# A change to a kernel

A Trainium2 kernel in Tile for eight cores. Each change is traced through the code before it is run; then its result is given, and at the end why.

## The inputs

From the reference program:

~~~python
kernel_name = 'mk_xattn_ffn_d1_seqx_r8_581a45'
~~~

The reference program's inputs, by name, type and shape, before any split over the cores:

~~~text
x: bfloat16 [16, 128, 256]
ctx_2048: bfloat16 [16, 128, 256]
L0_xattn_theta_w: bfloat16 [64, 128]
L0_xattn_theta_b: bfloat16 [64]
L0_xattn_phi_w: bfloat16 [64, 128]
L0_xattn_phi_b: bfloat16 [64]
L0_xattn_g_w: bfloat16 [64, 128]
L0_xattn_g_b: bfloat16 [64]
L0_xattn_ln_gamma: bfloat16 [64, 256]
L0_xattn_ln_beta: bfloat16 [64, 256]
L0_xattn_out_w: bfloat16 [128, 64]
L0_xattn_out_b: bfloat16 [128]
L0_ffn_Wg: bfloat16 [16, 256]
L0_ffn_W1: bfloat16 [16, 176, 256]
L0_ffn_W3: bfloat16 [16, 176, 256]
L0_ffn_W2: bfloat16 [16, 256, 176]
L0_ffn_Ws1: bfloat16 [352, 256]
L0_ffn_Ws3: bfloat16 [352, 256]
L0_ffn_Ws2: bfloat16 [256, 352]
~~~

## The kernel

This version passes the check below. Lines that stand in the diff are not repeated here, as marked.

~~~python
import concourse.bass as bass
import concourse.tile as tile
from concourse import mybir
from concourse.masks import make_identity
BF = mybir.dt.bfloat16
F32 = mybir.dt.float32
F32R = mybir.dt.float32r
# ... lines 8 to 392 stand in the diff
~~~

## The check

Each version is built for the chip and then run in the instruction-level simulator with its race detector on. The run must end, and the outputs must be finite and agree with the reference within bounds. A version can fail by a data race, a semaphore race, a deadlock, NaN or inf, wrong values, a read of memory that it has not written, or a refusal by the build. The simulator fills memory that was never written with NaN and refuses most reads of bytes that still belong to an earlier tile. Tile gives a tile its slot at its first write; tiles of one tag take their slots in the order in which the code first writes them, while other ready work may be reordered; a deadlock over slots is found when the kernel is built.

## Change 1, to the kernel above

~~~diff
--- before.py
+++ after.py
@@ -8,385 +8,437 @@
 ALU = mybir.AluOpType
 ACT = mybir.ActivationFunctionType
 AX = mybir.AxisListType
+ET = mybir.EngineType
 RG = [list(range(8))]
 EPS = 1e-5
 NE = 16
 INTER = 176
 SH = 352
+SHP = 384
 HALF = 8 * INTER
 def input_shard_spec():
     c8 = ("core_a", "core_b", "hbm")
     return {"x": (c8, None, None), "ctx_2048": (c8, None, None)}
 def kernel(tc, ins, outs):
     nc = tc.nc
-    out = outs[0]
     W = {k.replace("L0_", ""): v for k, v in ins.items()}
+    order = {ET.PE, ET.Activation, ET.DVE, ET.Pool, ET.SP}
     with tc.tile_pool(name="c", bufs=1) as cp, tc.tile_pool(name="w", bufs=2) as wp, tc.tile_pool(
         name="m", bufs=6
-    ) as mp, tc.tile_pool(name="ps", bufs=6, space=bass.MemoryType.PSUM) as pp, tc.tile_pool(
-        name="py", bufs=2, space=bass.MemoryType.PSUM
-    ) as yp:
-        def ps(shape, dt, name):
-            return pp.tile(shape, dt, name=name, tag="ps")
-        xt = cp.tile([128, 2, 256], BF, name="xt")
-        ct = cp.tile([128, 2, 256], BF, name="ct")
-        nc.sync.dma_start(out=xt[:], in_=W["x"].rearrange("b p t -> p b t"))
-        nc.scalar.dma_start(out=ct[:], in_=W["ctx_2048"].rearrange("b p t -> p b t"))
-        phT_b = cp.tile([128, 64], BF, name="phT_b")
-        thT_b = cp.tile([128, 64], BF, name="thT_b")
-        gT_b = cp.tile([128, 64], BF, name="gT_b")
-        nc.sync.dma_start_transpose(out=phT_b[:], in_=W["xattn_phi_w"][:, :])
-        nc.sync.dma_start_transpose(out=thT_b[:], in_=W["xattn_theta_w"][:, :])
-        nc.sync.dma_start_transpose(out=gT_b[:], in_=W["xattn_g_w"][:, :])
-        gb_bc = cp.tile([128, 64], BF, name="gb_bc")
-        thb = cp.tile([64, 1], BF, name="thb")
-        outb = cp.tile([128, 1], BF, name="outb")
-        ow_n = cp.tile([128, 64], BF, name="ow_n")
-        nc.gpsimd.dma_start(out=thb[:], in_=W["xattn_theta_b"][:].unsqueeze(1))
-        nc.gpsimd.dma_start(out=gb_bc[:], in_=W["xattn_g_b"][:].unsqueeze(0).to_broadcast([128, 64]))
-        nc.gpsimd.dma_start(out=outb[:], in_=W["xattn_out_b"][:].unsqueeze(1))
-        nc.gpsimd.dma_start(out=ow_n[:], in_=W["xattn_out_w"][:, :])
-        W2n = cp.tile([128, NE, 2, INTER], BF, name="W2n")
-        w2src = W["ffn_W2"].rearrange("e (p r) i -> p e (r i)", r=2)
+    ) as mp, tc.tile_pool(name="ps", bufs=8, space=bass.MemoryType.PSUM) as pp, tc.manual_schedule(engines=order):
+        body(nc, tc, W, outs[0], cp, wp, mp, pp)
+def body(nc, tc, W, out, cp, wp, mp, pp):
+    v, s, g, pe = nc.vector, nc.scalar, nc.gpsimd, nc.tensor
+    def ps(shape, dt, name):
+        return pp.tile(shape, dt, name=name, tag="ps")
+    xt = cp.tile([128, 2, 256], BF, name="xt")
+    ct = cp.tile([128, 2, 256], BF, name="ct")
+    nat = cp.tile([128, 3, 128], BF, name="nat")
+    v.memset(nat[64:128], 0.0)
+    thb = cp.tile([128, 1], BF, name="thb")
+    v.memset(thb[64:128], 0.0)
+    nc.sync.dma_start(out=xt[:], in_=W["x"].rearrange("b p t -> p b t"))
+    nc.scalar.dma_start(out=ct[:], in_=W["ctx_2048"].rearrange("b p t -> p b t"))
+    for i, n in enumerate(("theta_w", "phi_w", "g_w")):
+        nc.scalar.dma_start(out=nat[0:64, i], in_=W["xattn_" + n][:, :])
+    s.preload_act_table_set("natural_log_exp_and_others")
+    ident = cp.tile([128, 128], BF, name="ident")
+    make_identity(nc, ident[:])
+    gb_bc = cp.tile([128, 64], BF, name="gb_bc")
+    outb = cp.tile([128, 1], BF, name="outb")
+    ow_n = cp.tile([128, 64], BF, name="ow_n")
+    gam = cp.tile([64, 256], BF, name="gam")
+    bet = cp.tile([64, 256], BF, name="bet")
+    Wg_n = cp.tile([16, 256], BF, name="Wg_n")
+    g.dma_start(out=thb[0:64], in_=W["xattn_theta_b"][:].unsqueeze(1))
+    g.dma_start(out=gb_bc[:], in_=W["xattn_g_b"][:].unsqueeze(0).to_broadcast([128, 64]))
+    g.dma_start(out=ow_n[:], in_=W["xattn_out_w"][:, :])
+    g.dma_start(out=outb[:], in_=W["xattn_out_b"][:].unsqueeze(1))
+    g.dma_start(out=Wg_n[:], in_=W["ffn_Wg"][:, :])
+    g.dma_start(out=gam[:], in_=W["xattn_ln_gamma"][:, :])
+    g.dma_start(out=bet[:], in_=W["xattn_ln_beta"][:, :])
+    W2n = cp.tile([128, NE, 2, INTER], BF, name="W2n")
+    w2src = W["ffn_W2"].rearrange("e (p r) i -> p e (r i)", r=2)
+    for h in range(2):
+        s.dma_start(
+            out=W2n[:, 8 * h : 8 * h + 8].rearrange("p e r i -> p e (r i)"), in_=w2src[:, 8 * h : 8 * h + 8]
+        )
+    Ws2n = cp.tile([128, 2, SH], BF, name="Ws2n")
+    s.dma_start(out=Ws2n[:].rearrange("p r i -> p (r i)"), in_=W["ffn_Ws2"].rearrange("(p r) i -> p (r i)", r=2))
+    Ws1T = cp.tile([128, 2, SHP], BF, name="Ws1T")
+    Ws3T = cp.tile([128, 2, SHP], BF, name="Ws3T")
+    for t, n in ((Ws1T, "ffn_Ws1"), (Ws3T, "ffn_Ws3")):
+        v.memset(t[:, :, SH:SHP], 0.0)
+        nc.sync.dma_start_transpose(out=t[:, :, 0:SH], in_=W[n][:, :])
+    W1T = cp.tile([128, 2, NE * INTER], BF, name="W1T")
+    W3T = cp.tile([128, 2, NE * INTER], BF, name="W3T")
+    for h in range(2):
+        for t, n in ((W1T, "ffn_W1"), (W3T, "ffn_W3")):
+            nc.sync.dma_start_transpose(
+                out=t[:, :, h * HALF : (h + 1) * HALF],
+                in_=W[n].rearrange("e i d -> (e i) d")[h * HALF : (h + 1) * HALF, :],
+            )
+    epsb = cp.tile([128, 1], F32, name="epsb")
+    v.memset(epsb[:], EPS)
+    avg = cp.tile([128, 128], F32, name="avg")
+    v.memset(avg[:], 1.0 / 128.0)
+    gm8 = [cp.tile([128, 8], F32, name=f"gm8_{b}") for b in range(2)]
+    gx = [cp.tile([128, 2, 66], F32R, name=f"gx{b}") for b in range(2)]
+    for b in range(2):
+        v.memset(gm8[b][:], -1.0)
+        v.memset(gx[b][:, :, 64:66].bitcast(F32), 1.0)
+    identf = cp.tile([128, 128], F32, name="identf")
+    v.tensor_copy(identf[:], ident[:])
+    def rstd(var_ap, name, n, scale=1.0):
+        ln = wp.tile([128, n], F32, name=name + "_l")
+        s.activation(out=ln[:], in_=var_ap, func=ACT.Ln, bias=epsb[:], scale=scale)
+        r = wp.tile([128, n], F32, name=name + "_r")
+        s.activation(out=r[:], in_=ln[:], func=ACT.Exp, scale=-0.5)
+        return r
+    W2T = cp.tile([128, 22, 256], BF, name="W2T")
+    Ws2T = cp.tile([128, 3, 256], BF, name="Ws2T")
+    W2r = cp.tile([128, 2, NE, INTER], BF, name="W2r")
+    def w2_relay(q):
+        v.tensor_copy(W2r[:, :, 4 * q : 4 * q + 4].rearrange("p r e i -> p e r i"), W2n[:, 4 * q : 4 * q + 4])
+    def w2_chunk(h, j0):
+        nj = min(2, 11 - j0)
+        tp = ps([128, 2, 2, 128], BF, "w2p")
+        for jj in range(nj):
+            for r in range(2):
+                src = W2r[:, r, 8 * h : 8 * h + 8].rearrange("p e i -> p (e i)")[:, j0 + jj : HALF : 11]
+                pe.transpose(tp[:, jj, r], src, ident[:])
+        s.copy(
+            W2T[:, 11 * h + j0 : 11 * h + j0 + nj].rearrange("i j (p r) -> i j r p", r=2),
+            tp[:, 0:nj],
+        )
+    def ws2_chunk(j0, nj):
+        n = 128 if j0 == 0 else 96
+        tp = ps([128, 2, 2, 128], BF, "ws2p")
+        for jj in range(nj):
+            for r in range(2):
+                pe.transpose(tp[0:n, jj, r], Ws2n[:, r, 128 * (j0 + jj) : 128 * (j0 + jj) + n], ident[:])
+        s.copy(Ws2T[0:n, j0 : j0 + nj].rearrange("i j (p r) -> i j r p", r=2), tp[0:n, 0:nj])
+    fill = [lambda h=h, j=j: w2_chunk(h, j) for h in range(2) for j in range(0, 11, 2)]
+    fill += [lambda: ws2_chunk(0, 2), lambda: ws2_chunk(2, 1)]
+    def filler(n=1):
+        for _ in range(n):
+            if fill:
+                fill.pop(0)()
+    thbp = cp.tile([128, 1], F32, name="thbp")
+    thT = cp.tile([128, 128], BF, name="thT")
+    phT = cp.tile([128, 128], F32R, name="phT")
+    gT = cp.tile([128, 64], F32R, name="gT")
+    wtp = ps([128, 3, 128], BF, "wtp")
+    for i in range(3):
+        pe.transpose(wtp[:, i], nat[:, i], ident[:])
+    s.copy(thT[:], wtp[:, 0])
+    s.copy(phT[:], wtp[:, 1])
+    s.copy(gT[:], wtp[:, 2, 0:64])
+    st1 = cp.tile([128, 2, 6], F32, name="st1")
+    mv1 = cp.tile([128, 2, 2], F32, name="mv1")
+    S = [{}, {}]
+    for b in range(2):
+        v.bn_stats(out=st1[:, b], in_=xt[:, b])
+        v.bn_aggr(out=mv1[:, b], in_=st1[:, b])
+        S[b]["r1"] = rstd(mv1[:, b, 1:2], "ln1", 1)
+        if b == 0:
+            v.tensor_copy(thbp[:], thb[:])
+    xc = cp.tile([128, 2, 256], F32, name="xc")
+    g.tensor_tensor(out=xc[:], in0=xt[:], in1=ct[:], op=ALU.add)
+    g.tensor_scalar(out=xc[:], in0=xc[:], scalar1=outb[:], scalar2=None, op0=ALU.add)
+    def a_theta(b):
+        d = S[b]
+        thp = ps([128, 256], F32, "thp")
+        pe.matmul(thp[:], thT[:], ct[:, b], start=True, stop=True)
+        d["th"] = wp.tile([128, 256], F32R, name="th")
+        s.activation(out=d["th"][:], in_=thp[:], func=ACT.Identity, bias=thbp[:])
+    def a_xn(b):
+        d = S[b]
+        d["xn"] = wp.tile([128, 256], F32R, name="xn")
+        v.tensor_scalar(
+            out=d["xn"][:], in0=xt[:, b], scalar1=mv1[:, b, 0:1], scalar2=d["r1"][:], op0=ALU.subtract, op1=ALU.mult
+        )
+    def a_phi(b):
+        d = S[b]
+        php = ps([128, 256], F32, "php")
+        pe.matmul(php[:], phT[:], d["xn"][:], start=True, stop=True)
+        d["ph"] = wp.tile([128, 256], F32R, name="ph")
+        v.tensor_copy(d["ph"][:], php[:])
+        d["gp"] = ps([128, 2, 64], F32, "gp")
+        for k in range(2):
+            pe.matmul(d["gp"][:, k], d["xn"][:, k * 128 : k * 128 + 128], gT[:], start=True, stop=True)
+    def a_scores(b):
+        d = S[b]
+        sc = ps([128, 2, 256], F32, "sc")
+        for t in range(2):
+            pe.matmul(sc[:, t], d["th"][:, t * 128 : t * 128 + 128], d["ph"][:], start=True, stop=True)
+        d["negm"] = wp.tile([128, 2], BF, name="negm")
+        v.tensor_reduce(out=d["negm"][:], in_=sc[:], axis=AX.X, op=ALU.max, negate=True)
+        v.tensor_tensor(
+            out=gx[b][:, :, 0:64], in0=d["gp"][:], in1=gb_bc[:].unsqueeze(1).to_broadcast([128, 2, 64]), op=ALU.add
+        )
+        sT = d["sT"] = ps([128, 2, 256], F32, "sT")
+        for k in range(2):
+            pe.matmul(
+                sT[:, k], d["ph"][:, k * 128 : k * 128 + 128], d["th"][:], start=(k == 0), stop=False,
+                skip_group_check=True,
+            )
+    def a_exp(b):
+        d = S[b]
+        sT = d["sT"]
+        for k in range(2):
+            for t in range(2):
+                pe.matmul(
+                    sT[:, k, t * 128 : t * 128 + 128],
+                    d["negm"][:, t : t + 1].to_broadcast([128, 128]),
+                    ident[:],
+                    start=False,
+                    stop=(k == 1 and t == 1),
+                    skip_group_check=True,
+                )
+        d["ex"] = wp.tile([128, 2, 256], F32R, name="ex")
+        s.activation(out=d["ex"][:], in_=sT[:], func=ACT.Exp)
+    def a_tx(b):
+        d = S[b]
+        tp = ps([128, 2, 66], F32, "tp")
+        for t in range(2):
+            for k in range(2):
+                pe.matmul(
+                    tp[:, t], d["ex"][:, k, t * 128 : t * 128 + 128], gx[b][:, k], start=(k == 0), stop=(k == 1)
+                )
+        ri = wp.tile([128, 2], F32, name="ri")
+        v.reciprocal(ri[:], tp[:, :, 64])
+        tx = d["tx"] = wp.tile([128, 2, 64], F32, name="tx")
+        v.tensor_tensor(
+            out=tx[:], in0=tp[:, :, 0:64], in1=ri[:].unsqueeze(2).to_broadcast([128, 2, 64]), op=ALU.mult
+        )
+        d["hp"] = ps([64, 256], F32, "hp")
+        for t in range(2):
+            pe.transpose(d["hp"][:, t * 128 : t * 128 + 128], tx[:, t], identf[:])
+    def a_lnh(b):
+        d = S[b]
+        st = wp.tile([128, 6], F32, name="st")
+        mv = wp.tile([128, 2], F32, name="mv")
+        v.bn_stats(out=st[:], in_=d["tx"][:].rearrange("p a l -> p (a l)"))
+        v.bn_aggr(out=mv[:], in_=st[:])
+        v.scalar_tensor_tensor(
+            out=mv[:, 1:2], in0=mv[:, 0:1], scalar=mv[:, 0:1], in1=mv[:, 1:2], op0=ALU.mult, op1=ALU.add
+        )
+        d["mvp"] = ps([128, 2], F32, "mvp")
+        pe.matmul(d["mvp"][:], avg[:], mv[:], start=True, stop=True)
+    def a_lnh2(b):
+        d = S[b]
+        me = wp.tile([128, 2], F32, name="me")
+        v.tensor_copy(me[:], d["mvp"][:])
+        nv = wp.tile([128, 1], F32, name="nv")
+        v.scalar_tensor_tensor(
+            out=nv[:], in0=me[:, 0:1], scalar=me[:, 0:1], in1=me[:, 1:2], op0=ALU.mult, op1=ALU.subtract
+        )
+        rs = rstd(nv[:], "lnh", 1, scale=-1.0)
+        ha = wp.tile([64, 256], F32, name="ha")
+        v.scalar_tensor_tensor(
+            out=ha[:], in0=d["hp"][:], scalar=me[0:64, 0:1], in1=gam[:], op0=ALU.subtract, op1=ALU.mult
+        )
+        v.scalar_tensor_tensor(out=ha[:], in0=ha[:], scalar=rs[0:64], in1=bet[:], op0=ALU.mult, op1=ALU.add)
+        d["hr"] = wp.tile([64, 256], F32R, name="hr")
+        v.tensor_scalar(out=d["hr"][:], in0=ha[:], scalar1=0.0, scalar2=None, op0=ALU.max)
+    def a_x1(b):
+        d = S[b]
+        wt = ps([128, 256], F32, "wt")
+        pe.matmul(wt[:], owT[:], d["hr"][:], start=True, stop=True)
+        x1 = d["x1"] = cp.tile([128, 256], F32, name=f"x1_{b}")
+        v.tensor_tensor(out=x1[:], in0=wt[:], in1=xc[:, b], op=ALU.add)
+        s2 = wp.tile([128, 6], F32, name="s2")
+        m2 = d["m2"] = wp.tile([128, 2], F32, name="m2")
+        v.bn_stats(out=s2[:], in_=x1[:])
+        v.bn_aggr(out=m2[:], in_=s2[:])
+        d["r2"] = rstd(m2[:, 1:2], "ln2", 1)
+    def a_n2(b):
+        d = S[b]
+        n2 = wp.tile([128, 256], F32, name="n2")
+        v.tensor_scalar(
+            out=n2[:], in0=d["x1"][:], scalar1=d["m2"][:, 0:1], scalar2=d["r2"][:], op0=ALU.subtract, op1=ALU.mult
+        )
+        np_ = ps([128, 2, 128], F32, "np")
+        for k in range(2):
+            pe.transpose(np_[:, k], n2[:, k * 128 : k * 128 + 128], identf[:])
+        d["nr"] = wp.tile([128, 2, 128], F32R, name="nr")
+        s.copy(d["nr"][:], np_[:])
+        d["nb"] = cp.tile([128, 2, 128], BF, name=f"nb{b}")
+        v.tensor_copy(d["nb"][:], np_[:])
+    def r_logits(b):
+        d = S[b]
+        lg = ps([128, NE], F32, "lg")
+        for k in range(2):
+            pe.matmul(lg[:], d["nr"][:, k], WgT[:, k], start=(k == 0), stop=(k == 1))
+        nm = wp.tile([128, 1], F32, name="nm")
+        v.tensor_reduce(out=nm[:], in_=lg[:], axis=AX.X, op=ALU.max, negate=True)
+        e = d["e"] = wp.tile([128, NE], F32, name="e")
+        d["se"] = wp.tile([128, 1], F32, name="se")
+        s.activation(out=e[:], in_=lg[:], func=ACT.Exp, bias=nm[:], accum_out=d["se"][:])
+    def r_pick(b):
+        d = S[b]
+        e = d["e"]
+        g8 = gm8[b]
+        v.tensor_reduce(out=g8[:, 0:4], in_=e[:].rearrange("p (g m) -> p g m", g=4), axis=AX.X, op=ALU.max)
+        gt = wp.tile([128, 8], F32, name="gt")
+        v.max(out=gt[:], in_=g8[:])
+        mk = wp.tile([128, 4, 4], F32, name="mk")
+        v.scalar_tensor_tensor(
+            out=mk[:],
+            in0=g8[:, 0:4].unsqueeze(2).to_broadcast([128, 4, 4]),
+            scalar=gt[:, 1:2],
+            in1=e[:].rearrange("p (g m) -> p g m", g=4),
+            op0=ALU.is_ge,
+            op1=ALU.mult,
+        )
+        mk2 = mk[:].rearrange("p g m -> p (g m)")
+        t8 = wp.tile([128, 8], F32, name="t8")
+        v.max(out=t8[:], in_=mk2)
+        rse = wp.tile([128, 1], F32, name="rse")
+        v.reciprocal(rse[:], d["se"][:])
+        c0 = wp.tile([128, NE], F32, name="c0")
+        v.scalar_tensor_tensor(out=c0[:], in0=mk2, scalar=t8[:, 3:4], in1=mk2, op0=ALU.is_ge, op1=ALU.mult)
+        d["c1"] = wp.tile([128, NE, 16], BF, name="c1")
+        v.tensor_scalar(
+            out=d["c1"][:], in0=c0[:].unsqueeze(2).to_broadcast([128, NE, 16]), scalar1=rse[:], scalar2=None,
+            op0=ALU.mult,
+        )
+    def r_bcast(b):
+        d = S[b]
+        cb = ps([128, 2, 128], F32, "cb")
         for h in range(2):
-            nc.scalar.dma_start(
-                out=W2n[:, 8 * h : 8 * h + 8].rearrange("p e r i -> p e (r i)"), in_=w2src[:, 8 * h : 8 * h + 8]
+            pe.matmul(
+                cb[:, h], d["c1"][:, 8 * h : 8 * h + 8].rearrange("p e q -> p (e q)"), ident[:], start=True, stop=True
             )
-        Ws2n = cp.tile([128, 2, SH], BF, name="Ws2n")
-        nc.scalar.dma_start(
-            out=Ws2n[:].rearrange("p r i -> p (r i)"), in_=W["ffn_Ws2"].rearrange("(p r) i -> p (r i)", r=2)
-        )
-        gamT = cp.tile([128, 2, 64], BF, name="gamT")
-        betT = cp.tile([128, 2, 64], BF, name="betT")
-        WgT_b = cp.tile([128, 2, NE], BF, name="WgT_b")
-        nc.sync.dma_start_transpose(out=gamT[:], in_=W["xattn_ln_gamma"][:, :])
-        nc.sync.dma_start_transpose(out=betT[:], in_=W["xattn_ln_beta"][:, :])
-        nc.sync.dma_start_transpose(out=WgT_b[:], in_=W["ffn_Wg"][:, :])
-        SHP = 384
-        Ws1T = cp.tile([128, 2, SHP], BF, name="Ws1T")
-        Ws3T = cp.tile([128, 2, SHP], BF, name="Ws3T")
-        for t, n in ((Ws1T, "ffn_Ws1"), (Ws3T, "ffn_Ws3")):
-            nc.gpsimd.memset(t[:, :, SH:SHP], 0.0)
-            nc.sync.dma_start_transpose(out=t[:, :, 0:SH], in_=W[n][:, :])
-        W1T = cp.tile([128, 2, NE * INTER], BF, name="W1T")
-        W3T = cp.tile([128, 2, NE * INTER], BF, name="W3T")
-        for h in range(2):
-            for t, n in ((W1T, "ffn_W1"), (W3T, "ffn_W3")):
-                nc.sync.dma_start_transpose(
-                    out=t[:, :, h * HALF : (h + 1) * HALF],
-                    in_=W[n].rearrange("e i d -> (e i) d")[h * HALF : (h + 1) * HALF, :],
-                )
-        ident = cp.tile([128, 128], BF, name="ident")
-        make_identity(nc, ident[:])
-        identf = cp.tile([128, 128], F32, name="identf")
-        nc.gpsimd.tensor_copy(identf[:], ident[:])
-        mhalf = cp.tile([128, 2], F32, name="mhalf")
-        nc.gpsimd.memset(mhalf[:], -0.5)
-        avg = cp.tile([128, 128], F32, name="avg")
-        nc.gpsimd.memset(avg[:], 1.0 / 128.0)
-        gm8 = [cp.tile([128, 8], F32, name=f"gm8_{b}") for b in range(2)]
-        for t in gm8:
-            nc.gpsimd.memset(t[:], -1.0)
-        def rstd_of(var_ap, name, n):
-            ve = wp.tile([128, n], F32, name=name + "_ve")
-            nc.gpsimd.tensor_scalar(out=ve[:], in0=var_ap, scalar1=EPS, scalar2=None, op0=ALU.add)
-            r = wp.tile([128, n], F32, name=name + "_r")
-            nc.gpsimd.tensor_tensor(out=r[:], in0=ve[:], in1=mhalf[:, 0:n], op=ALU.pow)
-            return r
-        st1 = cp.tile([128, 2, 6], F32, name="st1")
-        mv1 = cp.tile([128, 2, 2], F32, name="mv1")
-        for b in range(2):
-            nc.vector.bn_stats(out=st1[:, b], in_=xt[:, b])
-            nc.vector.bn_aggr(out=mv1[:, b], in_=st1[:, b])
-        r1 = rstd_of(mv1[:, :, 1], "ln1", 2)
-        phT = cp.tile([128, 128], F32R, name="phT")
-        nc.gpsimd.memset(phT[:, 64:128].bitcast(F32), 0.0)
-        nc.vector.tensor_copy(phT[:, 0:64], phT_b[:])
-        gT = cp.tile([128, 64], F32R, name="gT")
-        nc.vector.tensor_copy(gT[:], gT_b[:])
-        thT = cp.tile([128, 128], BF, name="thT")
-        nc.gpsimd.memset(thT[:, 64:128], 0.0)
-        nc.gpsimd.tensor_copy(thT[:, 0:64], thT_b[:])
-        thbp = cp.tile([128, 1], F32, name="thbp")
-        nc.gpsimd.memset(thbp[:], 0.0)
-        nc.gpsimd.tensor_copy(thbp[0:64], thb[:])
-        WgT = cp.tile([128, 2, NE], F32R, name="WgT")
-        nc.gpsimd.tensor_copy(WgT[:], WgT_b[:])
-        owT = cp.tile([64, 128], F32R, name="owT")
-        owp = ps([64, 128], BF, "owp")
-        nc.tensor.transpose(owp[:], ow_n[:], ident[:])
-        nc.scalar.copy(owT[:], owp[:])
-        xc = cp.tile([128, 2, 256], F32, name="xc")
-        nc.gpsimd.tensor_tensor(out=xc[:], in0=xt[:], in1=ct[:], op=ALU.add)
-        nc.gpsimd.tensor_scalar(out=xc[:], in0=xc[:], scalar1=outb[:], scalar2=None, op0=ALU.add)
-        gx = []
-        for b in range(2):
-            t = cp.tile([128, 2, 66], F32R, name=f"gx{b}")
-            nc.gpsimd.memset(t[:, :, 64:66].bitcast(F32), 1.0)
-            gx.append(t)
-        x1s, xT = [], []
-        def attn(b):
-            xn = wp.tile([128, 256], F32R, name="xn")
-            nc.vector.tensor_scalar(
-                out=xn[:], in0=xt[:, b], scalar1=mv1[:, b, 0:1], scalar2=r1[:, b : b + 1], op0=ALU.subtract, op1=ALU.mult
-            )
-            thp = ps([128, 256], F32, "thp")
-            nc.tensor.matmul(thp[:], thT[:], ct[:, b], start=True, stop=True)
-            th = wp.tile([128, 256], F32R, name="th")
-            nc.scalar.activation(out=th[:], in_=thp[:], func=ACT.Identity, bias=thbp[:])
-            php = ps([128, 256], F32, "php")
-            nc.tensor.matmul(php[:], phT[:], xn[:], start=True, stop=True)
-            ph = wp.tile([128, 256], F32R, name="ph")
-            nc.vector.tensor_copy(ph[:], php[:])
-            gp = ps([128, 2, 64], F32, "gp")
-            for s in range(2):
-                nc.tensor.matmul(gp[:, s], xn[:, s * 128 : s * 128 + 128], gT[:], start=True, stop=True)
-            sc = ps([128, 2, 256], F32, "sc")
-            for t in range(2):
-                nc.tensor.matmul(sc[:, t], th[:, t * 128 : t * 128 + 128], ph[:], start=True, stop=True)
-            negm = wp.tile([128, 2], BF, name="negm")
-            nc.vector.tensor_reduce(out=negm[:], in_=sc[:], axis=AX.X, op=ALU.max, negate=True)
-            nc.vector.tensor_tensor(
-                out=gx[b][:, :, 0:64], in0=gp[:], in1=gb_bc[:].unsqueeze(1).to_broadcast([128, 2, 64]), op=ALU.add
-            )
-            sT = ps([128, 2, 256], F32, "sT")
-            for s in range(2):
-                nc.tensor.matmul(
-                    sT[:, s], ph[:, s * 128 : s * 128 + 128], th[:], start=(s == 0), stop=False, skip_group_check=True
-                )
-            for s in range(2):
-                for t in range(2):
-                    nc.tensor.matmul(
-                        sT[:, s, t * 128 : t * 128 + 128],
-                        negm[:, t : t + 1].to_broadcast([128, 128]),
-                        ident[:],
-                        start=False,
-                        stop=(s == 1 and t == 1),
-                        skip_group_check=True,
+        d["cw"] = cp.tile([128, 2, 128], BF, name=f"cw{b}")
+        v.tensor_copy(d["cw"][:], cb[:])
+    def lhs1(wt, k, tl):
+        kind, i = tl
+        if kind == "s":
+            return wt[:, k, 128 * i : 128 * i + 128]
+        h, j = divmod(i, 11)
+        return wt[:, k, h * HALF + j : (h + 1) * HALF : 11]
+    gs = [("s", 0), ("s", 1), ("s", 2)]
+    gr = [[("r", 11 * h + a + q) for q in range(n)] for h in range(2) for a, n in ((0, 4), (4, 4), (8, 3))]
+    def moe_l1(b, grp):
+        nb = S[b]["nb"]
+        p1 = ps([128, 4, 128], F32, "p1")
+        p3 = ps([128, 4, 128], F32, "p3")
+        for pt, wa, wb in ((p1, W1T, Ws1T), (p3, W3T, Ws3T)):
+            for q, tl in enumerate(grp):
+                for k in range(2):
+                    pe.matmul(
+                        pt[:, q], lhs1(wb if tl[0] == "s" else wa, k, tl), nb[:, k], start=(k == 0), stop=(k == 1)
                     )
-            ex = wp.tile([128, 2, 256], F32R, name="ex")
-            nc.scalar.activation(out=ex[:], in_=sT[:], func=ACT.Exp)
-            tp = ps([128, 2, 66], F32, "tp")
-            for t in range(2):
-                for s in range(2):
-                    nc.tensor.matmul(
-                        tp[:, t], ex[:, s, t * 128 : t * 128 + 128], gx[b][:, s], start=(s == 0), stop=(s == 1)
-                    )
-            ri = wp.tile([128, 2], F32, name="ri")
-            nc.vector.reciprocal(ri[:], tp[:, :, 64])
-            tx = wp.tile([128, 2, 64], F32, name="tx")
-            nc.vector.tensor_tensor(
-                out=tx[:], in0=tp[:, :, 0:64], in1=ri[:].unsqueeze(2).to_broadcast([128, 2, 64]), op=ALU.mult
-            )
-            st = wp.tile([128, 6], F32, name="st")
-            mv = wp.tile([128, 2], F32, name="mv")
-            nc.vector.bn_stats(out=st[:], in_=tx[:].rearrange("p a l -> p (a l)"))
-            nc.vector.bn_aggr(out=mv[:], in_=st[:])
-            nc.vector.scalar_tensor_tensor(
-                out=mv[:, 1:2], in0=mv[:, 0:1], scalar=mv[:, 0:1], in1=mv[:, 1:2], op0=ALU.mult, op1=ALU.add
-            )
-            mp_ = ps([128, 2], F32, "mvp")
-            nc.tensor.matmul(mp_[:], avg[:], mv[:], start=True, stop=True)
-            me = wp.tile([128, 2], F32, name="me")
-            nc.vector.tensor_copy(me[:], mp_[:])
-            msq = wp.tile([128, 1], F32, name="msq")
-            nc.vector.tensor_tensor(out=msq[:], in0=me[:, 0:1], in1=me[:, 0:1], op=ALU.mult)
-            vv = wp.tile([128, 1], F32, name="vv")
-            nc.vector.tensor_tensor(out=vv[:], in0=me[:, 1:2], in1=msq[:], op=ALU.subtract)
-            rs = rstd_of(vv[:], "lnh", 1)
-            ha = wp.tile([128, 2, 64], F32, name="ha")
-            nc.vector.scalar_tensor_tensor(
-                out=ha[:], in0=tx[:], scalar=me[:, 0:1], in1=gamT[:], op0=ALU.subtract, op1=ALU.mult
-            )
-            hb = wp.tile([128, 2, 64], F32, name="hb")
-            nc.vector.scalar_tensor_tensor(
-                out=hb[:], in0=ha[:], scalar=rs[:], in1=betT[:], op0=ALU.mult, op1=ALU.add
-            )
-            hp = ps([64, 256], F32, "hp")
-            for t in range(2):
-                nc.tensor.transpose(hp[:, t * 128 : t * 128 + 128], hb[:, t], identf[:])
-            hr = wp.tile([64, 256], F32R, name="hr")
-            nc.scalar.activation(out=hr[:], in_=hp[:], func=ACT.Relu)
-            wt = ps([128, 256], F32, "wt")
-            nc.tensor.matmul(wt[:], owT[:], hr[:], start=True, stop=True)
-            x1 = cp.tile([128, 256], F32, name=f"x1_{b}")
-            nc.vector.tensor_tensor(out=x1[:], in0=wt[:], in1=xc[:, b], op=ALU.add)
-            x1s.append(x1)
-            s2 = wp.tile([128, 6], F32, name="s2")
-            m2 = wp.tile([128, 2], F32, name="m2")
-            nc.vector.bn_stats(out=s2[:], in_=x1[:])
-            nc.vector.bn_aggr(out=m2[:], in_=s2[:])
-            r2 = rstd_of(m2[:, 1:2], "ln2", 1)
-            n2 = wp.tile([128, 256], F32, name="n2")
-            nc.vector.tensor_scalar(
-                out=n2[:], in0=x1[:], scalar1=m2[:, 0:1], scalar2=r2[:], op0=ALU.subtract, op1=ALU.mult
-            )
-            np_ = ps([128, 2, 128], F32, "np")
-            for k in range(2):
-                nc.tensor.transpose(np_[:, k], n2[:, k * 128 : k * 128 + 128], identf[:])
-            nb = cp.tile([128, 2, 128], BF, name=f"nb{b}")
-            nc.vector.tensor_copy(nb[:], np_[:])
-            nr = wp.tile([128, 2, 128], F32R, name="nr")
-            nc.scalar.copy(nr[:], np_[:])
-            xT.append((nb, nr))
-        cws = []
-        def router(b):
-            nr = xT[b][1]
-            lg = ps([128, NE], F32, "lg")
-            for k in range(2):
-                nc.tensor.matmul(lg[:], nr[:, k], WgT[:, k], start=(k == 0), stop=(k == 1))
-            nm = wp.tile([128, 1], F32, name="nm")
-            nc.vector.tensor_reduce(out=nm[:], in_=lg[:], axis=AX.X, op=ALU.max, negate=True)
-            e = wp.tile([128, NE], F32, name="e")
-            se = wp.tile([128, 1], F32, name="se")
-            nc.scalar.activation(out=e[:], in_=lg[:], func=ACT.Exp, bias=nm[:], accum_out=se[:])
-            rse = wp.tile([128, 1], F32, name="rse")
-            nc.vector.reciprocal(rse[:], se[:])
-            g8 = gm8[b]
-            nc.vector.tensor_reduce(
-                out=g8[:, 0:4], in_=e[:].rearrange("p (g m) -> p g m", g=4), axis=AX.X, op=ALU.max
-            )
-            gt = wp.tile([128, 8], F32, name="gt")
-            nc.vector.max(out=gt[:], in_=g8[:])
-            mk = wp.tile([128, 4, 4], F32, name="mk")
-            nc.vector.scalar_tensor_tensor(
-                out=mk[:],
-                in0=g8[:, 0:4].unsqueeze(2).to_broadcast([128, 4, 4]),
-                scalar=gt[:, 1:2],
-                in1=e[:].rearrange("p (g m) -> p g m", g=4),
-                op0=ALU.is_ge,
-                op1=ALU.mult,
-            )
-            mk2 = mk[:].rearrange("p g m -> p (g m)")
-            t8 = wp.tile([128, 8], F32, name="t8")
-            nc.vector.max(out=t8[:], in_=mk2)
-            c0 = wp.tile([128, NE], F32, name="c0")
-            nc.vector.scalar_tensor_tensor(
-                out=c0[:], in0=mk2, scalar=t8[:, 3:4], in1=mk2, op0=ALU.is_ge, op1=ALU.mult
-            )
-            c1 = wp.tile([128, NE, 16], BF, name="c1")
-            nc.vector.tensor_scalar(
-                out=c1[:], in0=c0[:].unsqueeze(2).to_broadcast([128, NE, 16]), scalar1=rse[:], scalar2=None, op0=ALU.mult
-            )
-            cb = ps([128, 2, 128], F32, "cb")
-            for h in range(2):
-                nc.tensor.matmul(
-                    cb[:, h],
-                    c1[:, 8 * h : 8 * h + 8].rearrange("p e q -> p (e q)"),
-                    ident[:],
-                    start=True,
-                    stop=True,
-                )
-            cw = cp.tile([128, 2, 128], BF, name=f"cw{b}")
-            nc.vector.tensor_copy(cw[:], cb[:])
-            cws.append(cw)
-        W2T = cp.tile([128, 22, 256], BF, name="W2T")
-        Ws2T = cp.tile([128, 3, 256], BF, name="Ws2T")
-        W2r = cp.tile([128, 2, NE, INTER], BF, name="W2r")
-        def w2_prep(h):
-            for e0 in range(8 * h, 8 * h + 8, 4):
-                nc.vector.tensor_copy(
-                    W2r[:, :, e0 : e0 + 4].rearrange("p r e i -> p e r i"), W2n[:, e0 : e0 + 4]
-                )
-            for j0 in range(0, 11, 2):
-                nj = min(2, 11 - j0)
-                tp = ps([128, 2, 256], BF, "w2p")
-                for jj in range(nj):
-                    j = j0 + jj
-                    for r in range(2):
-                        nc.tensor.transpose(
-                            tp[:, jj, r * 128 : r * 128 + 128],
-                            W2r[:, r, 8 * h : 8 * h + 8].rearrange("p e i -> p (e i)")[:, j : HALF : 11],
-                            ident[:],
-                        )
-                nc.scalar.copy(W2T[:, 11 * h + j0 : 11 * h + j0 + nj], tp[:, 0:nj])
-        def ws2_prep():
-            for j0, nj in ((0, 2), (2, 1)):
-                tp = ps([128, 2, 256], BF, "ws2p")
-                n = 128 if j0 == 0 else 96
-                for jj in range(nj):
-                    j = j0 + jj
-                    for r in range(2):
-                        nc.tensor.transpose(
-                            tp[0:n, jj, r * 128 : r * 128 + 128], Ws2n[:, r, 128 * j : 128 * j + n], ident[:]
-                        )
-                nc.scalar.copy(Ws2T[0:n, j0 : j0 + nj], tp[0:n, 0:nj])
-        def lhs1(wt, k, tl):
-            kind, i = tl
+        return p1, p3
+    def moe_act(b, grp, p1, p3):
+        n = len(grp)
+        sl = mp.tile([128, 4, 128], BF, name="sl")
+        s.activation(out=sl[:, 0:n], in_=p1[:, 0:n], func=ACT.Silu)
+        hm = mp.tile([128, 4, 128], BF, name="hm")
+        v.tensor_tensor(out=hm[:, 0:n], in0=sl[:, 0:n], in1=p3[:, 0:n], op=ALU.mult)
+        if grp[0][0] == "s":
+            return hm
+        hw = mp.tile([128, 4, 128], BF, name="hw")
+        half = grp[0][1] // 11
+        v.tensor_tensor(
+            out=hw[:, 0:n],
+            in0=hm[:, 0:n],
+            in1=S[b]["cw"][:, half].unsqueeze(1).to_broadcast([128, n, 128]),
+            op=ALU.mult,
+        )
+        return hw
+    def moe_l2(b, grp, hw):
+        d = S[b]
+        if "y" not in d:
+            d["y"], d["n"] = ps([128, 256], F32, "y"), 0
+        for q, (kind, i) in enumerate(grp):
             if kind == "s":
-                return wt[:, k, 128 * i : 128 * i + 128]
-            h, j = divmod(i, 11)
-            return wt[:, k, h * HALF + j : (h + 1) * HALF : 11]
-        groups = [[("s", 0), ("s", 1), ("s", 2)]]
-        for h in range(2):
-            for a, n in ((0, 4), (4, 4), (8, 3)):
-                groups.append([("r", 11 * h + a + q) for q in range(n)])
-        outs_sb = []
-        def moe(b):
-            nb = xT[b][0]
-            y = yp.tile([128, 256], F32, name="y", tag="y")
-            nmm = [0]
-            for gi, grp in enumerate(groups):
-                n = len(grp)
-                p1 = ps([128, 4, 128], F32, "p1")
-                p3 = ps([128, 4, 128], F32, "p3")
-                for pt, wa, wb in ((p1, W1T, Ws1T), (p3, W3T, Ws3T)):
-                    for q, tl in enumerate(grp):
-                        for k in range(2):
-                            nc.tensor.matmul(
-                                pt[:, q],
-                                lhs1(wb if tl[0] == "s" else wa, k, tl),
-                                nb[:, k],
-                                start=(k == 0),
-                                stop=(k == 1),
-                            )
-                sl = mp.tile([128, 4, 128], BF, name="sl")
-                nc.scalar.activation(out=sl[:, 0:n], in_=p1[:, 0:n], func=ACT.Silu)
-                hm = mp.tile([128, 4, 128], BF, name="hm")
-                nc.vector.tensor_tensor(out=hm[:, 0:n], in0=sl[:, 0:n], in1=p3[:, 0:n], op=ALU.mult)
-                if grp[0][0] == "r":
-                    hw = mp.tile([128, 4, 128], BF, name="hw")
-                    half = grp[0][1] // 11
-                    nc.vector.tensor_tensor(
-                        out=hw[:, 0:n],
-                        in0=hm[:, 0:n],
-                        in1=cws[b][:, half].unsqueeze(1).to_broadcast([128, n, 128]),
-                        op=ALU.mult,
-                    )
-                else:
-                    hw = hm
-                for q, tl in enumerate(grp):
-                    kind, i = tl
-                    if kind == "s":
-                        kk = 96 if i == 2 else 128
-                        l, r = hw[0:kk, q], Ws2T[0:kk, i]
-                    else:
-                        l, r = hw[:, q], W2T[:, i]
-                    nc.tensor.matmul(y[:], l, r, start=(nmm[0] == 0), stop=(nmm[0] == 24))
-                    nmm[0] += 1
-            o = cp.tile([128, 256], BF, name=f"o{b}")
-            nc.vector.tensor_tensor(
-                out=o[:].rearrange("t (p r) -> t p r", r=2),
-                in0=y[:].rearrange("t (r p) -> t p r", r=2),
-                in1=x1s[b][:].rearrange("t (p r) -> t p r", r=2),
-                op=ALU.add,
-            )
-            every = cp.tile([128, 8, 256], BF, name=f"every{b}")
-            nc.vector.tensor_copy(every[:, 0, 0:2], xT[0][0][:, 0, 0:2])
-            with tc.collective(replica_groups=RG, shared_outs=[every[:]], sems=1) as cc:
-                (recv,) = cc.sems
-                inc = cc.remote_dma_broadcast_einops(every[:], o[:], remote_sem=recv, repeat="R p f -> S p R f")
-                cc.wait_inc(recv, inc, acquire=[every[:]])
-            nc.sync.dma_start(
-                out=out.rearrange("(r two) p d -> two p r d", two=2)[b],
-                in_=every[:],
-            )
-        attn(0)
-        attn(1)
-        router(0)
-        router(1)
-        w2_prep(0)
-        w2_prep(1)
-        ws2_prep()
-        moe(0)
-        moe(1)
+                kk = 96 if i == 2 else 128
+                l, r = hw[0:kk, q], Ws2T[0:kk, i]
+            else:
+                l, r = hw[:, q], W2T[:, i]
+            pe.matmul(d["y"][:], l, r, start=(d["n"] == 0), stop=(d["n"] == 24))
+            d["n"] += 1
+    def finish(b):
+        d = S[b]
+        o = cp.tile([128, 256], BF, name=f"o{b}")
+        v.tensor_tensor(out=o[:], in0=d["y"][:], in1=d["x1"][:], op=ALU.add)
+        every = cp.tile([128, 8, 256], BF, name=f"every{b}")
+        v.tensor_copy(every[:, 0, 0:2], gate[:])
+        with tc.collective(replica_groups=RG, shared_outs=[every[:]], sems=1) as cc:
+            (recv,) = cc.sems
+            inc = cc.remote_dma_broadcast_einops(every[:], o[:], remote_sem=recv, repeat="R p f -> S p R f")
+            cc.wait_inc(recv, inc, acquire=[every[:]])
+        nc.sync.dma_start(out=out.rearrange("(r two) p d -> two p r d", two=2)[b], in_=every[:])
+    for b in range(2):
+        a_theta(b)
+    for b in range(2):
+        a_xn(b)
+        a_phi(b)
+    owT = cp.tile([64, 128], F32R, name="owT")
+    WgT = cp.tile([128, 2, NE], F32R, name="WgT")
+    owp = ps([64, 128], BF, "owp")
+    for b in range(2):
+        a_scores(b)
+    pe.transpose(owp[:], ow_n[:], ident[:])
+    s.copy(owT[:], owp[:])
+    wgp = ps([128, 2, NE], BF, "wgp")
+    for k in range(2):
+        pe.transpose(wgp[:, k], Wg_n[:, 128 * k : 128 * k + 128], ident[0:16, 0:16])
+    s.copy(WgT[:], wgp[:])
+    for b in range(2):
+        a_exp(b)
+    w2_relay(0)
+    w2_relay(1)
+    filler(2)
+    a_tx(0)
+    a_lnh(0)
+    a_tx(1)
+    filler(1)
+    a_lnh(1)
+    a_lnh2(0)
+    filler(1)
+    a_lnh2(1)
+    filler(1)
+    w2_relay(2)
+    a_x1(0)
+    filler(1)
+    a_x1(1)
+    filler(1)
+    a_n2(0)
+    w2_relay(3)
+    a_n2(1)
+    r_logits(0)
+    filler(1)
+    r_logits(1)
+    s.preload_act_table_set("silu_and_others")
+    r_pick(0)
+    r_pick(1)
+    units = [(0, gs), (0, gr[0]), (0, gr[1]), (1, gr[0]), (0, gr[2]), (1, gr[1]), (0, gr[3]), (1, gr[2])]
+    units += [(0, gr[4]), (1, gr[3]), (0, gr[5]), (1, gr[4]), (1, gr[5]), (1, gs)]
+    LAG = 2
+    gate = cp.tile([128, 2], BF, name="gate")
+    pend, done = [], {0: 0, 1: 0}
+    def drain_one():
+        b, grp, hw = pend.pop(0)
+        moe_l2(b, grp, hw)
+        done[b] += 1
+        if done[b] == 7:
+            finish(b)
+    for i, (b, grp) in enumerate(units):
+        p1, p3 = moe_l1(b, grp)
+        if i == 0:
+            r_bcast(0)
+        if i == 1:
+            r_bcast(1)
+        if grp is gr[3] and b == 0:
+            v.tensor_copy(gate[:], p3[:, 0, 0:2])
+        pend.append((b, grp, moe_act(b, grp, p1, p3)))
+        if i < 3:
+            filler(2)
+        if len(pend) > LAG:
+            drain_one()
+    while pend:
+        drain_one()
~~~

### Trace

1. Hunk list, in order.
 - `ET`, `SHP` and `tc.manual_schedule(engines=order)` are added. The PSUM pools `ps` (6) and `py` (2) become one tag `ps` with 8 slots.
 - Theta, phi and g weights load untransposed into `nat` and go through PE into `wtp`. `Wg_n`, `gam` and `bet` are natural loads.
 - `rstd` moves from GpSimd pow to Ln and Exp on ScalarE, with `epsb`.
 - W2 preparation is split into `w2_relay(q)`, which copies four experts, and `w2_chunk(h, j0)`, queued in `fill` and popped by `filler`. W2T columns become `(p r)`.
 - Attention and router are cut into stages. The layer norm is applied after the transpose, on `hp`.
 - The MoE runs as 14 interleaved units with `LAG = 2`. `y` takes tag `ps`. A `gate` tile feeds `every`.

2. `nat`: `v.memset(nat[64:128], 0.0)` writes rows 64–127, and the three DMAs write rows 0–63 for i = 0, 1, 2. All 128×3×128 elements have a writer before `pe.transpose(wtp[:, i], nat[:, i], ident[:])`. `wtp` takes 3·128·2 = 768 bytes, one bank. `thb` gets rows 64–127 from the memset and rows 0–63 from its DMA. Both are covered.

3. `rstd`: is Exp(−0.5·Ln(v+eps)) the old power? Yes. For the inner norm, `nv` is mean² − E[x²] = −var, and `scale=-1.0` turns it back. `epsb` is set before the first call. The closing line is `rs = rstd(nv[:], "lnh", 1, scale=-1.0)`.

4. Layer norm on `hp` [64,256]: `gam` and `bet` are [64,256] natural loads, and the mean and `rs` are equal on all partitions through `avg`. The operands `me[0:64, 0:1]` and `rs[0:64]` start at partition 0. `hp` is the only PSUM tensor input of its VectorE instruction, which the Trainium skill's PSUM page allows (at most one).

5. PSUM slots in code order: does the demand exceed 8? After `a_phi(1)`, `gp0` and `gp1` are held. `a_scores` adds `sc` and `sT` per b and then lets `gp` go, so at most six are live. In the middle `hp0`, `hp1`, `mvp0`, `mvp1` and one `w2p` make five. In the MoE, `y0`, `y1`, `p1`, `p3`, and `cb` or one `w2p`, make five. Each tile is one bank, the largest being 2·256·4 = 2048 bytes. Live demand stays below eight.

6. `sT` accumulation: k = 0 has `start=True`, which clears the bank's written-bits. k = 1 with `start=False` finds clear bits and overwrites. `a_exp` then adds. The transposes and matmuls between go to other banks, so the group is intact. In `p1` and `p3` each q group finishes before the next q starts, and clearing bits leaves data alone.

7. The fill list: `[lambda h=h, j=j: w2_chunk(h, j) for h in range(2) for j in range(0, 11, 2)]` has j = 0, 2, 4, 6, 8, 10, so six items for h = 0 (items 1–6), six for h = 1 (items 7–12), then two shared chunks (13, 14). Pops: 7 by `filler(1)` after `a_x1(1)`, 8 between the logits, then three times 2 in the unit loop, giving 14. All are popped.

8. Which experts does a chunk read? `src = W2r[:, r, 8 * h : 8 * h + 8].rearrange("p e i -> p (e i)")[:, j0 + jj : HALF : 11]`. With HALF = 1408, j0 = 0, jj = 0, the columns are 0, 11, …, 1397: 128 columns over all eight experts, 16 per expert of 176. So h = 0 needs experts 0–7, which are relays 0 and 1. h = 1 needs experts 8–15, relays 2 and 3.

9. Are the relays issued before their chunks? Running the tail:
 - `w2_relay(0)`, `w2_relay(1)`, `filler(2)`: items 1, 2 (h0 j0, j2). Covered.
 - After `a_tx(1)`: item 3 (j4). After `a_lnh2(0)`: item 4 (j6). After `a_lnh2(1)`: item 5 (j8).
 - `w2_relay(2)` writes experts 8–11.
 - After `a_x1(0)`: item 6 (h0 j10, nj = 1). Covered.
 - After `a_x1(1)`: item 7, which is h = 1, j0 = 0.
 - Then `a_n2(0)`, and only then `w2_relay(3)`, which writes experts 12–15.
 
 Item 7 therefore reads flat columns 704–1407 of its half before any instruction has written them. `W2r` has no other writer: no memset, and no DMA.

10. Could timing save it? Dependencies follow the traced order: the four transposes of item 7 have a read-after-write edge to `w2_relay(2)` only, and `w2_relay(3)` comes later as a write after that read. The late copy is held behind the transposes, so the early read is certain. `W2r` sits in pool `c` with `bufs=1` under its own name, so no earlier tile filled those bytes. They hold the simulator's NaN.

11. Consequence: `w2p` would carry NaN into `W2T[:, 11]` and `W2T[:, 12]`, used as `W2T[:, i]` by `gr[3]`, and so into `y`, `o` and both outputs. Items 8 on follow `w2_relay(3)` and are complete.

12. Remaining places. W2T: view `i j (p r) -> i j r p` matches `tp` [i, j, r, p], so `y` is in natural column order and `o = y + x1` is right. Counts: 3 + 22 = 25 matmuls, stop at n = 24. `gate` is written at i = 6, and `finish(0)` runs at i = 12, after (0, gr[5]) of i = 10 is drained. `mp` holds at most three pending tiles against six slots. What `preload_act_table_set` does inside is not printed.

13. Weighing: the only fault found is the early read of W2r experts 12–15 by the seventh filler item, met on every schedule. It is a read of memory never written; NaN in the outputs is its follow-on. The forecast is a failure by that read, with the NaN label as the nearest alternative.

Verdict before the run: it reads memory that it has not written, or goes out of bounds (chance of passing: 4 in 100).

### Result

The version produced NaN or inf.

~~~text
concourse.bass_interp.WorkerFailure: Worker process crashed during simulation: 1 (exit code 1), 2 (exit code 1), 3 (exit code 1), 4 (exit code 1), 5 (exit code 1), 6 (exit code 1), 7 (exit code 1), 8 (exit code 1)
Worker 1 raised bass_rust.NonfiniteError: w2p_391 has 32768 nan elements, 50%
(The other workers' errors are in this exception's `raised`, and on stderr.)
~~~

## Trying a fix

Step 9 found this fault: `w2p_391` is filler item 7's tile. Experts 12–15 supply 64 of each transpose's 128 columns, hence 64 partitions × 512 = 32768 NaN elements, 50%. `w2_relay(3)` must precede that `filler(1)`; placing it directly before changes least.

~~~diff
--- before.py
+++ after.py
@@ -407,7 +407,7 @@
     filler(1)
     a_x1(1)
+    w2_relay(3)
     filler(1)
     a_n2(0)
-    w2_relay(3)
     a_n2(1)
     r_logits(0)
~~~

Relays 2 and 3 now both stand before items 7 to 12, so every expert those chunks read is written. No tile, pop count or PSUM slot demand changes, and `w2_relay(3)` needs only `W2n`, which no compute stage produces, so its new place closes no cycle. The remaining risk is a fault hidden behind the NaN, in the MoE tail, the table preloads or the gated collective; the trace found none. Chance of passing: 87 in 100.

The patched version passed the check.

The run confirms that `w2_relay(3)` ahead of item 7 removes the NaN and that nothing else in this version fails the check; it was not run on a chip. The patch cures the fault. It gives up only the late place of the copy: in code order the relay's VectorE copy now precedes the work of `a_n2(0)`. Popping item 7 after the old `w2_relay(3)` would also order the read after the write.

## Why change 1 failed

The deciding rules come from the check's text and from how Tile orders traced accesses. Memory never written holds NaN, and a read does not wait for a write traced after it. A copy traced later is a write after that read and cannot feed it.

Before the change, `w2_prep(h)` copied both four-expert blocks of its half directly before the chunks of that half, so no chunk could precede its relay.

On a chip the code shows harm too: the transposes would take whatever bytes lay in `W2r`, giving wrong weights in `W2T[:, 11]` and `W2T[:, 12]` (not run).

The trace in hindsight. The cause was right: steps 8 to 10 decided it, by setting the columns of item 7 against the relays traced before it.

The verdict's label was wrong, and step 13 ranked the labels wrongly in "a failure by that read, with the NaN label as the nearest alternative": the simulator let the read through and reported the NaN elements in the transposed tile, so NaN was the result itself. Step 11's path onward to the outputs was not seen, since the run stopped at that tile.

Step 12 left `preload_act_table_set` unseen. The pass of the patched version settles the doubts over slots and tables as far as the check goes, and nothing about a chip.

To carry over. When preparation work is split into a queue popped at scattered points, number every pop and list, for each item, the slices it reads against the copies traced before that pop. A copy traced later does not feed the read but is ordered after it.
